# Preparing the next chunk's segment-start marks one chunk ahead in the attention phase's segmented maximum (ScalarE and TensorE sides)

A Trainium2 kernel in raw Bass, reviewed for correctness before it was run.

## The reference

~~~python
import numpy as np
import jax
import jax.numpy as jnp
def _softmax(x, axis=-1):
    return jax.nn.softmax(x, axis=axis)
def _gelu(x):
    return jax.nn.gelu(x, approximate=True)
def _silu(x):
    return jax.nn.silu(x)
def _sigmoid(x):
    return jax.nn.sigmoid(x)
def _layernorm(x, axis=-1, eps=1e-05):
    m = jnp.mean(x, axis=axis, keepdims=True)
    v = jnp.var(x, axis=axis, keepdims=True)
    return (x - m) / jnp.sqrt(v + eps)
def _scatter_add(tgt, idx, src, axis=0):
    return tgt.at[idx].add(src)
def _segment_sum(src, seg, n):
    return jax.ops.segment_sum(src, seg, n)
kernel_name = 'mk_gnn_ffn_d1_gnn_r32_b0f516'
def setup_inputs(seed: int=0):
    np.random.seed(seed)
    _w = jnp.asarray
    def _rec_inputs():
        import jax
        import jax.numpy as jnp
        _gk = jax.random.key(seed)
        x = -8.776e-05 + 1 * jax.random.normal(jax.random.fold_in(_gk, 1), (3125, 256), jnp.float32)
        _s = jax.random.randint(jax.random.fold_in(_gk, 2), (25000,), 0, 3125, jnp.int32)
        _d = jax.random.randint(jax.random.fold_in(_gk, 3), (25000,), 0, 3125, jnp.int32)
        _loop = jnp.arange(3125, dtype=jnp.int32)
        src = jnp.concatenate([_s, _d, _loop])
        dst = jnp.concatenate([_d, _s, _loop])
        _o = jnp.argsort(dst, stable=True)
        src = src[_o]
        dst = dst[_o]
        return (x, src, dst)
    x, src, dst = _rec_inputs()
    def _L0_gnn_setup():
        import jax, jax.numpy as jnp
        import numpy as np
        N = 625
        E = 10000
        HID = 256
        H = 4
        D = HID // H
        FF = 4 * HID
        def _layernorm(x, g, b, eps=1e-05):
            mu = jnp.mean(x, axis=-1, keepdims=True)
            var = jnp.var(x, axis=-1, keepdims=True)
            return (x - mu) * jax.lax.rsqrt(var + eps) * g + b
        def _transformer_conv(x, edge_index, Wq, bq, Wk, bk, Wv, bv, Wskip, bskip):
            src, dst = (edge_index[0], edge_index[1])
            n = x.shape[0]
            q = (x @ Wq + bq).reshape(n, H, D)
            k = (x @ Wk + bk).reshape(n, H, D)
            v = (x @ Wv + bv).reshape(n, H, D)
            qi = q[dst]
            kj = k[src]
            vj = v[src]
            alpha = jnp.sum(qi * kj, axis=-1) / jnp.sqrt(jnp.float32(D))
            m = jax.ops.segment_max(alpha, dst, num_segments=n)
            ex = jnp.exp(alpha - m[dst])
            denom = jax.ops.segment_sum(ex, dst, num_segments=n)
            a = ex / (denom[dst] + 1e-16)
            out = jax.ops.segment_sum(a[..., None] * vj, dst, num_segments=n)
            out = out.reshape(n, H * D)
            return out + x @ Wskip + bskip
        key = jax.random.key(seed)
        ks = jax.random.split(key, 20)
        w = lambda i, sh: jax.random.normal(ks[i], sh, dtype=jnp.float32) * 0.02
        return {'x': jax.random.normal(ks[0], (N, HID), dtype=jnp.float32), 'edge_index': jax.random.randint(ks[1], (2, E), 0, N, dtype=jnp.int64), 'Wq': w(2, (HID, HID)), 'bq': jnp.zeros((HID,), jnp.float32), 'Wk': w(3, (HID, HID)), 'bk': jnp.zeros((HID,), jnp.float32), 'Wv': w(4, (HID, HID)), 'bv': jnp.zeros((HID,), jnp.float32), 'Wskip': w(5, (HID, HID)), 'bskip': jnp.zeros((HID,), jnp.float32), 'ln1_g': jnp.ones((HID,), jnp.float32), 'ln1_b': jnp.zeros((HID,), jnp.float32), 'W1': w(6, (HID, FF)), 'b1': jnp.zeros((FF,), jnp.float32), 'W2': w(7, (FF, HID)), 'b2': jnp.zeros((HID,), jnp.float32), 'ln2_g': jnp.ones((HID,), jnp.float32), 'ln2_b': jnp.zeros((HID,), jnp.float32)}
    _L0_gnn_all = _L0_gnn_setup()
    _L0_gnn_in = {k: v for k, v in _L0_gnn_all.items() if k in ('Wq', 'bq', 'Wk', 'bk', 'Wv', 'bv', 'Wskip', 'bskip', 'ln1_g', 'ln1_b', 'W1', 'b1', 'W2', 'b2', 'ln2_g', 'ln2_b')}
    del _L0_gnn_all
    def _L0_ffn_setup():
        import jax, jax.numpy as jnp
        import numpy as np
        BN_EPS = 0.001
        def _bn(h, g, b, m, v):
            return g * (h - m) * jax.lax.rsqrt(v + BN_EPS) + b
        key = jax.random.key(seed)
        ks = jax.random.split(key, 8)
        B, F, Df = (256, 64, 256)
        E, H, D = (8, 256, 256)
        s1 = 1.0 / np.sqrt(Df)
        s2 = 1.0 / np.sqrt(H)
        return {'x': jax.random.normal(ks[0], (B, F, Df), jnp.float32), 'Wr': jax.random.normal(ks[1], (Df, E), jnp.float32) * s1, 'br': jnp.zeros((E,), jnp.float32), 'W1': jax.random.normal(ks[2], (E, Df, H), jnp.float32) * s1, 'b1': jnp.zeros((E, H), jnp.float32), 'g1': jnp.ones((E, H), jnp.float32), 'be1': jnp.zeros((E, H), jnp.float32), 'm1': jnp.zeros((E, H), jnp.float32), 'v1': jnp.ones((E, H), jnp.float32), 'W2': jax.random.normal(ks[3], (E, H, H), jnp.float32) * s2, 'b2': jnp.zeros((E, H), jnp.float32), 'g2': jnp.ones((E, H), jnp.float32), 'be2': jnp.zeros((E, H), jnp.float32), 'm2': jnp.zeros((E, H), jnp.float32), 'v2': jnp.ones((E, H), jnp.float32), 'Wo': jax.random.normal(ks[4], (E, H, D), jnp.float32) * s2, 'bo': jnp.zeros((E, D), jnp.float32)}
    _L0_ffn_all = _L0_ffn_setup()
    _L0_ffn_in = {k: v for k, v in _L0_ffn_all.items() if k in ('Wr', 'br', 'W1', 'b1', 'g1', 'be1', 'm1', 'v1', 'W2', 'b2', 'g2', 'be2', 'm2', 'v2', 'Wo', 'bo')}
    del _L0_ffn_all
    return {'x': x, 'src': src, 'dst': dst, 'L0_gnn_Wq': _L0_gnn_in['Wq'], 'L0_gnn_bq': _L0_gnn_in['bq'], 'L0_gnn_Wk': _L0_gnn_in['Wk'], 'L0_gnn_bk': _L0_gnn_in['bk'], 'L0_gnn_Wv': _L0_gnn_in['Wv'], 'L0_gnn_bv': _L0_gnn_in['bv'], 'L0_gnn_Wskip': _L0_gnn_in['Wskip'], 'L0_gnn_bskip': _L0_gnn_in['bskip'], 'L0_gnn_ln1_g': _L0_gnn_in['ln1_g'], 'L0_gnn_ln1_b': _L0_gnn_in['ln1_b'], 'L0_gnn_W1': _L0_gnn_in['W1'], 'L0_gnn_b1': _L0_gnn_in['b1'], 'L0_gnn_W2': _L0_gnn_in['W2'], 'L0_gnn_b2': _L0_gnn_in['b2'], 'L0_gnn_ln2_g': _L0_gnn_in['ln2_g'], 'L0_gnn_ln2_b': _L0_gnn_in['ln2_b'], 'L0_ffn_Wr': _L0_ffn_in['Wr'], 'L0_ffn_br': _L0_ffn_in['br'], 'L0_ffn_W1': _L0_ffn_in['W1'], 'L0_ffn_b1': _L0_ffn_in['b1'], 'L0_ffn_g1': _L0_ffn_in['g1'], 'L0_ffn_be1': _L0_ffn_in['be1'], 'L0_ffn_m1': _L0_ffn_in['m1'], 'L0_ffn_v1': _L0_ffn_in['v1'], 'L0_ffn_W2': _L0_ffn_in['W2'], 'L0_ffn_b2': _L0_ffn_in['b2'], 'L0_ffn_g2': _L0_ffn_in['g2'], 'L0_ffn_be2': _L0_ffn_in['be2'], 'L0_ffn_m2': _L0_ffn_in['m2'], 'L0_ffn_v2': _L0_ffn_in['v2'], 'L0_ffn_Wo': _L0_ffn_in['Wo'], 'L0_ffn_bo': _L0_ffn_in['bo']}
def reference(x, src, dst, L0_gnn_Wq, L0_gnn_bq, L0_gnn_Wk, L0_gnn_bk, L0_gnn_Wv, L0_gnn_bv, L0_gnn_Wskip, L0_gnn_bskip, L0_gnn_ln1_g, L0_gnn_ln1_b, L0_gnn_W1, L0_gnn_b1, L0_gnn_W2, L0_gnn_b2, L0_gnn_ln2_g, L0_gnn_ln2_b, L0_ffn_Wr, L0_ffn_br, L0_ffn_W1, L0_ffn_b1, L0_ffn_g1, L0_ffn_be1, L0_ffn_m1, L0_ffn_v1, L0_ffn_W2, L0_ffn_b2, L0_ffn_g2, L0_ffn_be2, L0_ffn_m2, L0_ffn_v2, L0_ffn_Wo, L0_ffn_bo):
    import jax
    import jax.numpy as jnp
    def _L0_gnn_ref(x, edge_index, Wq, bq, Wk, bk, Wv, bv, Wskip, bskip, ln1_g, ln1_b, W1, b1, W2, b2, ln2_g, ln2_b):
        import jax, jax.numpy as jnp
        import numpy as np
        N = 625
        E = 10000
        HID = 256
        H = 4
        D = HID // H
        FF = 4 * HID
        def _layernorm(x, g, b, eps=1e-05):
            mu = jnp.mean(x, axis=-1, keepdims=True)
            var = jnp.var(x, axis=-1, keepdims=True)
            return (x - mu) * jax.lax.rsqrt(var + eps) * g + b
        def _transformer_conv(x, edge_index, Wq, bq, Wk, bk, Wv, bv, Wskip, bskip):
            src, dst = (edge_index[0], edge_index[1])
            n = x.shape[0]
            q = (x @ Wq + bq).reshape(n, H, D)
            k = (x @ Wk + bk).reshape(n, H, D)
            v = (x @ Wv + bv).reshape(n, H, D)
            qi = q[dst]
            kj = k[src]
            vj = v[src]
            alpha = jnp.sum(qi * kj, axis=-1) / jnp.sqrt(jnp.float32(D))
            m = jax.ops.segment_max(alpha, dst, num_segments=n)
            ex = jnp.exp(alpha - m[dst])
            denom = jax.ops.segment_sum(ex, dst, num_segments=n)
            a = ex / (denom[dst] + 1e-16)
            out = jax.ops.segment_sum(a[..., None] * vj, dst, num_segments=n)
            out = out.reshape(n, H * D)
            return out + x @ Wskip + bskip
        x_new = _transformer_conv(x, edge_index, Wq, bq, Wk, bk, Wv, bv, Wskip, bskip)
        h = _layernorm(x + x_new, ln1_g, ln1_b)
        ffn = jax.nn.gelu(h @ W1 + b1, approximate=False) @ W2 + b2
        return _layernorm(h + ffn, ln2_g, ln2_b)
    def _L0_ffn_ref(x, Wr, br, W1, b1, g1, be1, m1, v1, W2, b2, g2, be2, m2, v2, Wo, bo):
        import jax, jax.numpy as jnp
        import numpy as np
        BN_EPS = 0.001
        def _bn(h, g, b, m, v):
            return g * (h - m) * jax.lax.rsqrt(v + BN_EPS) + b
        feat = jnp.mean(x, axis=0)
        w = jax.nn.softmax(feat @ Wr + br, axis=-1)
        h = jnp.einsum('bfd,edh->bfeh', x, W1) + b1
        h = jax.nn.relu(_bn(h, g1, be1, m1, v1))
        h = jnp.einsum('bfeh,ehk->bfek', h, W2) + b2
        h = jax.nn.relu(_bn(h, g2, be2, m2, v2))
        y = jnp.einsum('bfeh,ehd->bfed', h, Wo) + bo
        return jnp.einsum('bfed,fe->bfd', y, w)
    edge_index = jnp.stack([src, dst])
    x = x + _L0_gnn_ref(_layernorm(x, axis=-1), edge_index, L0_gnn_Wq, L0_gnn_bq, L0_gnn_Wk, L0_gnn_bk, L0_gnn_Wv, L0_gnn_bv, L0_gnn_Wskip, L0_gnn_bskip, L0_gnn_ln1_g, L0_gnn_ln1_b, L0_gnn_W1, L0_gnn_b1, L0_gnn_W2, L0_gnn_b2, L0_gnn_ln2_g, L0_gnn_ln2_b)
    x = x + _L0_ffn_ref(_layernorm(x, axis=-1)[None], L0_ffn_Wr, L0_ffn_br, L0_ffn_W1, L0_ffn_b1, L0_ffn_g1, L0_ffn_be1, L0_ffn_m1, L0_ffn_v1, L0_ffn_W2, L0_ffn_b2, L0_ffn_g2, L0_ffn_be2, L0_ffn_m2, L0_ffn_v2, L0_ffn_Wo, L0_ffn_bo)[0]
    return x
_drawn_inputs = setup_inputs
def setup_inputs(seed=0):
    import zlib
    import numpy as np
    out = dict(_drawn_inputs(seed))
    spreads = {'L0_gnn_bq': (0.0, 0.8),
     'L0_gnn_bk': (0.0, 0.8),
     'L0_gnn_bv': (0.0, 0.1),
     'L0_gnn_bskip': (0.0, 0.1),
     'L0_gnn_ln1_g': (1.0, 0.2),
     'L0_gnn_ln1_b': (0.0, 0.1),
     'L0_gnn_b1': (0.0, 0.448),
     'L0_gnn_b2': (0.0, 0.1),
     'L0_gnn_ln2_g': (1.0, 0.2),
     'L0_gnn_ln2_b': (0.0, 0.1),
     'L0_ffn_br': (0.0, 0.45),
     'L0_ffn_b1': (0.0, 0.612),
     'L0_ffn_g1': (1.0, 0.592),
     'L0_ffn_be1': (0.0, 0.626),
     'L0_ffn_m1': (0.0, 0.605),
     'L0_ffn_v1': (1.0, 0.6),
     'L0_ffn_b2': (0.0, 0.439),
     'L0_ffn_g2': (1.0, 0.565),
     'L0_ffn_be2': (0.0, 0.457),
     'L0_ffn_m2': (0.0, 0.45),
     'L0_ffn_v2': (1.0, 0.6),
     'L0_ffn_bo': (0.0, 0.328)}
    factors = {'L0_gnn_Wq': 8.0, 'L0_gnn_Wk': 8.0}
    for name, (base, spread) in spreads.items():
        noise = np.random.default_rng([zlib.crc32(name.encode()), seed]).standard_normal(out[name].shape)
        drawn = base * np.exp(spread * noise) if base else spread * noise
        out[name] = jnp.asarray(drawn.astype(out[name].dtype))
    for name, factor in factors.items():
        out[name] = (out[name] * factor).astype(out[name].dtype)
    return out
~~~

## The kernel before

This version passed the check below.

Parts that the change does not touch are left out, as marked.

~~~python
from contextlib import ExitStack
import concourse.bass as bass
from concourse import mybir
F32 = mybir.dt.float32
BF16 = mybir.dt.bfloat16
F32R = mybir.dt.float32r
I32 = mybir.dt.int32
ALU = mybir.AluOpType
ACT = mybir.ActivationFunctionType
AX = mybir.AxisListType
P = 128
N, HID, E = 3125, 256, 53125
H, D = 4, 64
FF = 4 * HID
NB, BP = 25, 128
NPAD = NB * BP
FULL = N // BP
REST = N - FULL * BP
KC = HID // P
LT = 2
TL = LT * P
TILES = (E + TL - 1) // TL
TG, TP = 2, TILES // 2
STEPS = TILES + NB - 1
CP = 8
C = STEPS // CP
SG, SP_ = 2, STEPS // 2
W = LT * CP
CR = 4
RING = CR * CP
R = H * W
HW_ = D + 1
HALFW = H * HW_
KVW = 2 * HALFW
NEG = -1.0e30
FAR = 8192.0
PV_LAG = CP + 6
SUM_LAG = CP + 8
ADD_LAG = SUM_LAG + 1
LATE = STEPS - SUM_LAG + 1
NQ, NA, NO = 4, 2, 4
FC = FF // P
CW = 4 * BP
CH = [3, 4, 4, 4, 4, 3, 3]
NC = len(CH)
NPT = NC * FC
S_LAG = 2
NE = 8
XP = [(0, 4), (4, 12), (12, 20), (20, NB)]
EV = TP // 16 * 16
PARTS = [(0, REST // 16 * 16), (REST // 16 * 16, REST)]
RC = -(-REST // 8) * 8
SGRP = [(0, 4), (4, 8), (8, 12), (12, 16), (16, 20), (20, NB)]
KVB = 4
QEARLY = 9
NP = 2 * NE
NJ = NE * NC
LATE_X = {(0, 0): NC - 2, (0, 1): NC - 2, (3, 0): NC - 1, (3, 1): NC - 1}
LATE_R = {2: NC - 2, 5: NC - 1}
NBA = NB - CH[-1] - CH[-2]
BIAS = NC + 2
LG_AT = [g + 2 * (g >= NC - 2) for g in range(NC)]
LG_DONE = (NC, NC + 4)
LN_EPS = 1e-5
BN_EPS = 1e-3
SCALE = float(D) ** -0.5
def held(eng, turn):
    eng.sem_inc(turn, 1)
def project(nc, ctx, io, keep):
    c = ExitStack()
    with c:
        def sb(name, shape, dt=F32):
            return c.enter_context(nc.sbuf_tensor(name, shape, dt))
        def pb(name, shape):
            return c.enter_context(nc.psum_tensor(name, shape, F32))
        def sem(name):
            return ctx.enter_context(nc.semaphore(name))
# ... lines 78 to 131 left out
        s_srcI, s_dstR, s_edge = sem("s_srcI"), sem("s_dstR"), sem("s_edge")
        ident, iotaF, iotaP, one = keep["ident"], keep["iotaF"], keep["iotaP"], keep["one"]
        ones = keep["ones"]
        acc, wqs, bqs, onesr = keep["acc"], keep["wqs"], keep["bqs"], keep["onesr"]
# ... lines 136 to 141 left out
        PART = TG * TL
        LAST = (TP - 1) * PART
# ... lines 144 to 147 left out
        AT_COUNT, AT_TILES, AT_TABLES, AT_ROWS = 4, 6, 15, 17
        AT_RECORDS, AT_FIRSTS, AT_INDEX, AT_RELATIVE, AT_PLACES, AT_ENDS = 2, 5, 7, 13, 16, 18
# ... lines 150 to 262 left out
        def _(pe):
            def rows(t):
# ... lines 265 to 267 left out
                for k in range(KC):
                    last = nc.tensor.transpose(psT[t % 2][:, k * P:(k + 1) * P], xn[:, t % 4, k * P:(k + 1) * P], ident[:, :])
                last.then_inc(s_tr, 1)
            def products(t):
# ... lines 272 to 281 left out
            for t in range(NB):
# ... lines 283 to 297 left out
                if t == AT_TABLES:
                    pe.wait_ge(s_mins, 3 * LT)
                    for k in range(3):
                        for l in range(LT):
                            for g in range(SG):
                                a = drel[:, g, l * P:(l + 1) * P] if k == 1 else grec[:, g, k * TL + l * P:k * TL + (l + 1) * P]
                                at = l * STEPS + g * SP_
                                last = nc.tensor.transpose(psX[k][:, at:at + SP_], a, ident[0:SP_, 0:SP_])
                    last.then_inc(s_tabpe, 1)
                if t == AT_ROWS:
                    pe.wait_ge(s_srcI, 2)
                    pe.wait_ge(s_dstR, 3)
                    for k, ps in ((0, psX[2]), (1, psX[0]), (2, psX[1])):
                        for l in range(LT):
                            for g in range(SG):
                                at = l * STEPS + g * SP_
                                last = nc.tensor.matmul(ps[0:1, at:at + SP_], mins[:, k, l, g:g + 1], ident[0:SP_, 0:SP_],
                                                        start=True, stop=True)
                    last.then_inc(s_tabpe, 1)
        @block.vector
        def _(dve):
# ... lines 319 to 322 left out
            dve.wait_ge(s_const, 3)
            nc.vector.tensor_scalar(ident[:, :], iotaF[:, :], iotaP[:, 0:1], None, ALU.is_equal).then_inc(s_const, 1)
            def stats(t):
                nc.vector.bn_stats(st[:, t, :], xs[:, t, :]).then_inc(s_st, 1)
# ... lines 327 to 384 left out
            def query_rows():
                dve.wait_ge(s_wqs, 32)
                for k in range(KC):
                    a = HID + k * P
                    nc.vector.tensor_tensor(wqs[:, k, a:a + P], wqs[:, k, a:a + P], ident[:, :], ALU.add)
                dve.wait_ge(s_bqs, 64)
                nc.vector.tensor_copy(bqs[:, :], bqf[:, :]).then_inc(s_const, 1)
# ... lines 392 to 454 left out
(V_ALPHA, V_F1, V_CARRY, V_INH, V_CIN, V_F2, V_B1, V_BACK, V_IV, V_FD, V_FMIN, V_OH0, V_NEXT, V_BIN, V_G,
 V_DIFF, V_FAC) = range(1, 18)
NV = 17
(T_IN, T_TAIL, T_CARRY, T_HEAD, T_IV, T_OUT, T_FAC) = range(1, 8)
NT = 7
def attend(nc, ctx, io, keep):
    c = ExitStack()
    with c:
        def sb(name, shape, dt=F32):
            return c.enter_context(nc.sbuf_tensor(name, shape, dt))
        def pb(name, shape):
            return c.enter_context(nc.psum_tensor(name, shape, F32))
        def sem(name):
            return ctx.enter_context(nc.semaphore(name))
        ident, iotaF, iotaP, one = keep["ident"], keep["iotaF"], keep["iotaP"], keep["one"]
        q3, acc, brow = keep["q3"], keep["acc"], keep["brow"]
        wqs, bqs, onesr = keep["wqs"], keep["bqs"], keep["onesr"]
        s_kvo, s_drel = keep["s_kvo"], keep["s_drel"]
        dstR, valN = keep["dstR"], keep["valN"]
        ring = sb("ring", [P, W, CR + 1, HALFW])
        stc = sb("stc", [P, 2, H, W])
        ohT = [sb(f"ohT{b}", [BP, W * P], BF16) for b in range(2)]
        noh = sb("noh", [BP, CR])
# ... lines 478 to 480 left out
        alpha = sb("alpha", [P, 2, H, W])
        alm = sb("alm", [P, H, W])
        dif = sb("dif", [P, H, W])
        nrow = sb("nrow", [R, P])
# ... lines 485 to 493 left out
        inh = sb("inh", [1, H, W])
        fd = sb("fd", [1, H])
        fm = sb("fm", [1, H])
        fx = sb("fx", [1, H])
        fac = sb("fac", [BP, H])
        qst = sb("qst", [BP, 2, 2 * HID])
        psQ = [pb(f"psQ{b}", [P, 512]) for b in range(NQ)]
        psA = [pb(f"psA{b}", [P, 512]) for b in range(NA)]
        psM = pb("psM", [P, 512])
        psR = pb("psR", [P, 512])
        tails = psR[0:1, 0:H * (W + 1)].rearrange("p (h w) -> p h w", h=H)
        heads = psR[0:1, 256:256 + H * (W + 1)].rearrange("p (h w) -> p h w", h=H)
        GM = 264
        s_set = sem("s_set")
        s_stc = sem("s_stc")
        s_kv = [sem(f"s_kv{k}") for k in range(CP)]
        s_bc = [sem(f"s_bc{b}") for b in range(2)]
        s_oht, s_noh = sem("s_oht"), sem("s_noh")
        s_qe, s_prod, s_alpha = sem("s_qe"), sem("s_prod"), sem("s_alpha")
        s_mv, s_mp = sem("s_maxv"), sem("s_maxp")
        s_nrow, s_exp, s_fx, s_resc = sem("s_nrow"), sem("s_exp"), sem("s_fx"), sem("s_rescaled")
        s_pvd = sem("s_pv_dve")
        s_pv, s_oh, s_ohp, s_agg, s_acc = sem("s_pv"), sem("s_oh"), sem("s_oh_pool"), sem("s_agg"), sem("s_acc")
        s_qp, s_qhi, s_qr1, s_qmid, s_qlo = sem("s_qp"), sem("s_qhi"), sem("s_qr1"), sem("s_qmid"), sem("s_qlo")
        s_qres, s_zero = sem("s_qres"), sem("s_zero")
        s_reso = [sem(f"s_reso{b}") for b in range(2)]
        s_w1, s_row, s_hvd, s_res = sem("t_w1"), sem("t_row"), sem("t_hvd"), sem("t_res")
        keep.update(s_w1=s_w1, s_row=s_row, s_hvd=s_hvd, s_res=s_res)
        res_v = io["res"].rearrange("(t p) d -> p t d", p=BP)
        drel_row = io["drel"].rearrange("s l -> (s l)")
        block = c.enter_context(nc.Block())
        def walk(at):
            for place in range(STEPS + ADD_LAG):
                at(place // RING, place % RING, place < RING)
        def live(i, j, fresh, lag=0):
            return 0 <= RING * i + j - lag < STEPS
        def staged(i, j, fresh):
            return live(i, j - j % CP, fresh, CP)
        def onehot(b, k):
            if b < STEPS - NO:
                return oh[:, b % RING % NO, k, :]
            n = b - (STEPS - NO)
            return prod[:, n // 2, (n % 2) * LT * BP + k * BP:(n % 2) * LT * BP + (k + 1) * BP]
        def shared(i, j):
            return RING * i + j >= STEPS
        @block.sync
        def _(sp):
            def fetch(cc, par, fresh):
                if not fresh:
                    sp.wait_ge(s_qe, CP * (cc - 1))
                    sp.wait_ge(s_noh, cc - 1)
                sp.dma_start(ohT[par][:, :], drel_row[bass.ds(cc * (W * P), W * P)].partition_broadcast(BP)
                             ).then_inc(s_bc[par], 16)
            def store(t):
                sp.wait_ge(s_qres, t + 1)
                sp.dma_start(res_v[:, t, :], qst[:, t % 2, HID:2 * HID]).then_inc(s_reso[t % 2], 16)
            sp.wait_ge(s_drel, 16)
            fetch(0, 0, True)
            fetch(1, 1, True)
            for t in range(QEARLY + CP):
                store(t)
            fetch(2, 0, False)
            for t in range(QEARLY + CP, NB):
                store(t)
            fetch(3, 1, False)
            sp.wait_ge(s_qp, NB)
            for b in range(2):
                sp.wait_ge(s_reso[b], 16 * len(range(b, NB, 2)))
            sp.dma_start(wqs[:, :, :].rearrange("p k (t d) -> p (k t) d", d=HID)[:, 0:CH[0], :], res_v[:, 0:CH[0], :]).then_inc(s_res, 16)
            sp.dma_start(keep["gf"][:, :, :].rearrange("p (k q) n -> p k (q n)", k=KC),
                         io["L0_gnn_W1"].rearrange("(k p) n -> p k n", p=P)).then_inc(s_w1, 16)
            for n, a in (("g1b", "ln1_g"), ("be1", "ln1_b")):
                sp.dma_start(keep[n][:, :], io["L0_gnn_" + a].partition_broadcast(BP)).then_inc(s_row, 16)
            sp.dma_start(keep["b2f"][0:2, :], io["L0_gnn_b2"].partition_broadcast(2)).then_inc(s_row, 16)
            sp.dma_start(keep["b1r"][:, :], io["L0_gnn_b1"].rearrange("(c p) -> c p", p=P)).then_inc(s_row, 16)
            sp.dma_start(io["roots"].rearrange("l (q b) -> q l b", b=16), keep["vf"][:, :, :]).then_inc(s_hvd, 16)
            for cc in range(CR, C):
                fetch(cc, cc % 2, False)
            for b in range(2):
                sp.wait_ge(s_reso[b], 16 * len(range(b, NB, 2)))
        @block.gpsimd
        def _(pool):
            def at(i, j, fresh):
                if not live(i, j, fresh):
                    return
                step = RING * i + j
                if fresh and j == 0:
                    for b in range(KVB):
                        pool.wait_ge(s_kvo[b], 16 * len(range(b, NB, KVB)))
                if not (fresh and j < CP):
                    pool.wait_ge(s_prod, step - CP + 1)
                if not (fresh and j < RING - CP):
                    pool.wait_ge(s_agg, step - (RING - CP) + 1)
                for k in range(LT):
                    nc.gpsimd.indirect_dma_start(
                        out=ring[:, LT * (j % CP) + k, j // CP:j // CP + 2, :].rearrange("p t e -> p (t e)"),
                        out_offset=None, in_=io["kv"],
                        in_offset=bass.IndirectOffsetOnAxis(ap=keep["srcI"][:, LT * step + k:LT * step + k + 1], axis=0)
                    ).then_inc(s_kv[j % CP], 16)
            walk(at)
            for b in range(LATE, STEPS):
                if b < STEPS - NO:
                    pool.wait_ge(s_agg, b - NO + 1)
                else:
                    pool.wait_ge(s_alpha, STEPS)
                for k in range(LT):
                    last = nc.gpsimd.tensor_scalar(onehot(b, k), iotaF[:, 0:BP], dstR[:, LT * b + k:LT * b + k + 1],
                                                   None, ALU.is_equal)
                last.then_inc(s_ohp, 1)
        @block.scalar
        def _(act):
            def project_out(t):
                act.wait_ge(s_qp, t + 1)
                if t >= 2:
                    act.wait_ge(s_qlo, t - 1)
                    act.wait_ge(s_reso[t % 2], 16 * (t // 2))
                nc.scalar.activation(qst[:, t % 2, :], psA[t % NA][:, :], ACT.Copy).then_inc(s_qres, 1)
                act.wait_ge(s_qres, t + 1)
                nc.scalar.activation(q3[:, 0, t, :], qst[:, t % 2, 0:HID], ACT.Copy).then_inc(s_qhi, 1)
                nc.scalar.activation(acc[:, t, 0:HID].rearrange("p (k n) -> p k n", k=KC),
                                     iotaF[:, :].unsqueeze(1).broadcast_to([P, KC, P]), ACT.Copy, scale=0.0).then_inc(s_zero, 1)
                act.wait_ge(s_qr1, t + 1)
                nc.scalar.activation(q3[:, 1, t, :], qst[:, t % 2, 0:HID], ACT.Copy).then_inc(s_qmid, 1)
            def starts(m, par):
                nc.scalar.activation(stc[:, par, :, :], keep["startN"][:, bass.ds(W * m, W)].unsqueeze(1).broadcast_to([P, H, W]),
                                     ACT.Copy).then_inc(s_stc, 1)
            for t in range(QEARLY):
                project_out(t)
            def at(i, j, fresh):
                if fresh and QEARLY + j < NB:
                    project_out(QEARLY + j)
                m = CR * i + j // CP - 1
                jj = j % CP
                if staged(i, j, fresh):
                    if jj == 0:
                        starts(m, (j // CP - 1) % 2)
                        act.wait_ge(s_mp, NT * m + T_IN)
                        nc.scalar.activation(nrow[:, 0:P], psM[0:R, P:2 * P], ACT.Copy).then_inc(s_nrow, 1)
                    if jj == 6:
                        act.wait_ge(s_mv, NV * m + V_FMIN)
                        nc.scalar.activation(fx[:, :], fm[:, :], ACT.Exp, scale=SCALE).then_inc(s_fx, 1)
                        act.wait_ge(s_mv, NV * m + V_DIFF)
                        out = ring[:, :, (j // CP - 1) % CR, :].rearrange("p w (h e) -> p h w e", h=H)[:, :, :, D]
                        nc.scalar.activation(out, dif[:, :, :], ACT.Exp, scale=SCALE).then_inc(s_exp, 1)
                if live(i, j, fresh, PV_LAG):
                    sj = (j - PV_LAG) % RING
                    bc = CR * i + (j - PV_LAG) // CP
                    act.wait_ge(s_exp, bc + 1)
                    for k in range(LT if shared(i, j) is False else 1):
                        for h in range(H):
                            row = ring[:, LT * (sj % CP) + k, sj // CP, h * HW_:(h + 1) * HW_]
                            last = nc.scalar.activation(row[:, 0:D], row[:, 0:D], ACT.Copy, scale=row[:, D:HW_])
                    last.then_inc(s_pv, 1)
            walk(at)
        @block.tensor
        def _(pe):
            def expand(i, j, fresh):
                step, cc, par, jj = RING * i + j, CR * i + j // CP, j // CP % 2, j % CP
                if jj == 0:
                    pe.wait_ge(s_oht, cc + 1)
                if fresh and j < NB:
                    pe.wait_ge(s_qlo, j + 1)
                if not (fresh and j < NQ):
                    pe.wait_ge(s_prod, step - NQ + 1)
                blk = nc.tensor.value_load(brow[0:1, bass.ds(step, 1)], min_val=0, max_val=NB - 1)
                for k in range(LT):
                    w = LT * jj + k
                    for part in range(3):
                        last = nc.tensor.matmul(psQ[j % NQ][:, k * HID:(k + 1) * HID], ohT[par][:, w * P:(w + 1) * P],
                                                q3[:, part, bass.ds(blk, 1), :].rearrange("p a d -> p (a d)"),
                                                start=(part == 0), stop=(part == 2))
                last.then_inc(s_qe, 1)
            def rest(i, j, fresh):
                m = CR * i + j // CP - 1
                mpar = (j // CP - 1) % 2
                jj = j % CP if staged(i, j, fresh) else None
                if live(i, j, fresh, SUM_LAG):
                    b = RING * i + j - SUM_LAG
                    sj = (j - SUM_LAG) % RING
                    pe.wait_ge(s_pv, b + 1)
                    if b >= STEPS - PV_LAG:
                        pe.wait_ge(s_pvd, b - (STEPS - PV_LAG) + 1)
                    if b < LATE:
                        pe.wait_ge(s_oh, b + 1)
                    else:
                        pe.wait_ge(s_ohp, b - LATE + 1)
                    if fresh and j == SUM_LAG:
                        pe.wait_ge(s_qres, NB)
                    if not (fresh and j < SUM_LAG + NA):
                        pe.wait_ge(s_acc, b - NA + 1)
                    for k in range(LT):
                        last = nc.tensor.matmul(psA[sj % NA][0:BP, 0:HALFW], onehot(b, k),
                                                ring[:, LT * (sj % CP) + k, sj // CP, :], start=(k == 0), stop=(k == LT - 1))
                    last.then_inc(s_agg, 1)
                if jj == 0:
                    pe.wait_ge(s_mv, NV * m + V_ALPHA)
                    pe.wait_ge(s_stc, m + 1)
                    nc.tensor.transpose(psM[0:R, 0:P], alm[:, :, :].rearrange("p h w -> p (h w)"), ident[:, :])
                    nc.tensor.transpose(psM[0:R, P:2 * P], stc[:, mpar, :, :].rearrange("p h w -> p (h w)"),
                                        ident[:, :]).then_inc(s_mp, 1)
                if jj == 1:
                    pe.wait_ge(s_mv, NV * m + V_F1)
                    nc.tensor.matmul(tails[:, :, 1:W + 1], F1[:, P - 1:P], ident[0:R, 0:R], start=True, stop=True).then_inc(s_mp, 1)
                if jj == 2:
                    pe.wait_ge(s_mv, NV * m + V_INH)
                    nc.tensor.matmul(psR[0:R, 128:129], inh[:, :, :].rearrange("p h w -> p (h w)"), one[0:1, 0:1],
                                     start=True, stop=True).then_inc(s_mp, 1)
                if jj == 3:
                    pe.wait_ge(s_mv, NV * m + V_B1)
                    nc.tensor.matmul(heads[:, :, 0:W], B1[:, 0:1], ident[0:R, 0:R], start=True, stop=True).then_inc(s_mp, 1)
                if jj == 4:
                    pe.wait_ge(s_mv, NV * m + V_FD)
                    nc.tensor.matmul(psR[0:R, 384:385], iv[:, :, :].rearrange("p h w -> p (h w)"), one[0:1, 0:1],
                                     start=True, stop=True).then_inc(s_mp, 1)
                if jj == 5:
                    pe.wait_ge(s_mv, NV * m + V_G)
                    nc.tensor.transpose(psM[:, GM:GM + R], Gm[:, :], ident[0:R, 0:R]).then_inc(s_mp, 1)
                if jj == 6:
                    pe.wait_ge(s_fx, m + 1)
                    pe.wait_ge(s_mv, NV * m + V_DIFF)
                    nc.tensor.matmul(psM[0:BP, 400:400 + H], oh0[:, :], fx[:, :], start=True, stop=True).then_inc(s_mp, 1)
            def project(t):
                if t >= NA:
                    pe.wait_ge(s_qres, t - NA + 1)
                for k in range(KC):
                    nc.tensor.matmul(psA[t % NA][:, :], acc[:, t, k * P:(k + 1) * P], wqs[:, k, :], start=(k == 0), stop=False)
                nc.tensor.matmul(psA[t % NA][:, :], onesr[:, :], bqs[:, :], start=False, stop=True).then_inc(s_qp, 1)
            for t in range(QEARLY):
                project(t)
            def at(i, j, fresh):
                if live(i, j, fresh):
                    expand(i, j, fresh)
                if fresh and QEARLY + j < NB:
                    project(QEARLY + j)
                if j > 0:
                    rest(i, j - 1, fresh)
                elif not fresh:
                    rest(i - 1, RING - 1, False)
            walk(at)
        @block.vector
        def _(dve):
            nc.vector.memset(psM[0:R, 2 * P:2 * P + 1], 0.0).then_inc(s_set, 1)
            nc.vector.memset(tails, NEG).then_inc(s_set, 1)
            nc.vector.memset(heads, NEG).then_inc(s_set, 1)
            dve.wait_ge(s_set, 3)
            def build(turn, cc, q):
                dve.wait_ge(s_bc[q % 2], 16 * turn + 16)
                nc.vector.tensor_scalar(ohT[q % 2][:, :], ohT[q % 2][:, :], iotaP[0:BP, 0:1], None, ALU.is_equal).then_inc(s_oht, 1)
                dve.wait_ge(s_oht, cc + 1)
                nc.vector.tensor_scalar(noh[:, q:q + 1], ohT[q % 2][:, 0:1], -1.0, 1.0, ALU.mult, ALU.add).then_inc(s_noh, 1)
            def remainder(t):
                dve.wait_ge(s_qhi, t + 1)
                nc.vector.tensor_tensor(qst[:, t % 2, 0:HID], qst[:, t % 2, 0:HID], q3[:, 0, t, :], ALU.subtract).then_inc(s_qr1, 1)
            def lowest(t):
                dve.wait_ge(s_qmid, t + 1)
                nc.vector.tensor_tensor(q3[:, 2, t, :], qst[:, t % 2, 0:HID], q3[:, 1, t, :], ALU.subtract).then_inc(s_qlo, 1)
            remainder(0)
            remainder(1)
            lowest(0)
            build(0, 0, 0)
            for t in range(2, QEARLY):
                remainder(t)
                lowest(t - 1)
            def maximum(i, j, part):
                m = CR * i + j // CP - 1
                mpar = (j // CP - 1) % 2
                mv, mp = NV * m, NT * m
                at = (j % CP, part)
                def seen(n):
                    dve.wait_ge(s_mv, mv + n)
                if at == (0, 0):
                    dve.wait_ge(s_alpha, CP * m + CP)
                    nc.vector.tensor_tensor(alm[:, :, :], alpha[:, mpar, :, :],
                                            valN[:, bass.ds(W * m, W)].unsqueeze(1).broadcast_to([P, H, W]), ALU.add).then_inc(s_mv, 1)
                if at == (1, 0):
                    dve.wait_ge(s_mp, mp + T_IN)
                    dve.wait_ge(s_nrow, m + 1)
                    nc.vector.tensor_tensor_scan(out=F1[:, :], data0=nrow[:, 0:P], data1=psM[0:R, 0:P], initial=NEG,
                                                 op0=ALU.add, op1=ALU.max).then_inc(s_mv, 1)
                if at == (2, 1):
                    dve.wait_ge(s_mp, mp + T_TAIL)
                    nc.vector.tensor_tensor_scan(out=carry[:, :, :].rearrange("p h w -> p (h w)"),
                                                 data0=keep["fwd"][:, bass.ds(m, 1), :, :].rearrange("p c h w -> p (c h w)"),
                                                 data1=tails.rearrange("p h w -> p (h w)"),
                                                 initial=NEG, op0=ALU.add, op1=ALU.max).then_inc(s_mv, 1)
                if at == (2, 2):
                    seen(V_CARRY)
                    nc.vector.tensor_copy(inh[:, :, :], carry[:, :, 0:W]).then_inc(s_mv, 1)
                if at == (3, 0):
                    dve.wait_ge(s_mp, mp + T_CARRY)
                    nc.vector.tensor_copy(cin[:, :], psR[0:R, 128:129]).then_inc(s_mv, 1)
                if at == (3, 1):
                    seen(V_CIN)
                    nc.vector.tensor_tensor_scan(out=F2[:, :], data0=nrow[:, 0:P], data1=psM[0:R, 0:P], initial=cin[:, 0:1],
                                                 op0=ALU.add, op1=ALU.max).then_inc(s_mv, 1)
                if at == (3, 2):
                    seen(V_F2)
                    nc.vector.tensor_tensor_scan(out=B1[:, ::-1], data0=psM[0:R, P + 1:2 * P + 1][:, ::-1], data1=F2[:, ::-1], initial=NEG,
                                                 op0=ALU.add, op1=ALU.max).then_inc(s_mv, 1)
                if at == (4, 1):
                    dve.wait_ge(s_mp, mp + T_HEAD)
                    nc.vector.tensor_tensor_scan(out=back[:, :, :].rearrange("p h w -> p (h w)")[:, ::-1],
                                                 data0=keep["bwd"][:, bass.ds(m, 1), :, :].rearrange("p c h w -> p (c h w)"),
                                                 data1=heads.rearrange("p h w -> p (h w)")[:, ::-1],
                                                 initial=NEG, op0=ALU.add, op1=ALU.max).then_inc(s_mv, 1)
                if at == (4, 2):
                    seen(V_BACK)
                    nc.vector.tensor_tensor(iv[:, :, :], back[:, :, 1:W + 1],
                                            keep["nxt"][:, bass.ds(m, 1), :].broadcast_to([1, H, W]), ALU.add).then_inc(s_mv, 1)
                    nc.vector.tensor_tensor(fd[:, :], tails[:, :, 0], back[:, :, 0], ALU.subtract).then_inc(s_mv, 1)
                if at == (5, 0):
                    seen(V_FD)
                    nc.vector.tensor_scalar(fm[:, :], fd[:, :], 0.0, None, ALU.min).then_inc(s_mv, 1)
                    nc.vector.tensor_scalar(oh0[:, :], iotaF[0:1, 0:BP], dstR[0:1, bass.ds(W * m, 1)], None,
                                            ALU.is_equal).then_inc(s_mv, 1)
                    dve.wait_ge(s_mp, mp + T_IV)
                    nc.vector.tensor_copy(tails[:, :, 0], carry[:, :, W]).then_inc(s_mv, 1)
                    nc.vector.tensor_copy(bin_[:, :], psR[0:R, 384:385]).then_inc(s_mv, 1)
                if at == (5, 1):
                    seen(V_BIN)
                    nc.vector.tensor_tensor_scan(out=Gm[:, ::-1], data0=psM[0:R, P + 1:2 * P + 1][:, ::-1], data1=F2[:, ::-1],
                                                 initial=bin_[:, 0:1], op0=ALU.add, op1=ALU.max).then_inc(s_mv, 1)
                if at == (6, 0):
                    dve.wait_ge(s_mp, mp + T_OUT)
                    nc.vector.tensor_tensor(dif[:, :, :], alm[:, :, :], psM[:, GM:GM + R].rearrange("p (h w) -> p h w", h=H),
                                            ALU.subtract).then_inc(s_mv, 1)
                if at == (7, 0):
                    dve.wait_ge(s_mp, mp + T_FAC)
                    at_noh = (j // CP - 1) % CR
                    nc.vector.tensor_scalar(fac[:, :], psM[0:BP, 400:400 + H], noh[:, at_noh:at_noh + 1], None,
                                            ALU.add).then_inc(s_mv, 1)
            def at(i, j, fresh):
                step = RING * i + j
                cc, q, jj = CR * i + j // CP, j // CP, j % CP
                now = staged(i, j, fresh)
                if live(i, j, fresh, ADD_LAG):
                    b = step - ADD_LAG
                    blk = nc.vector.value_load(brow[0:1, bass.ds(b, 1)], min_val=0, max_val=NB - 1)
                if live(i, j, fresh):
                    dve.wait_ge(s_kv[jj], 16 * LT * (cc + 1))
                    dve.wait_ge(s_qe, step + 1)
                    if not (fresh and j < 2):
                        dve.wait_ge(s_alpha, step - 1)
                    nc.vector.tensor_tensor(prod[:, j % 2, :].rearrange("p (k d) -> p k d", k=LT),
                                            psQ[j % NQ][:, :].rearrange("p (k d) -> p k d", k=LT),
                                            ring[:, LT * jj:LT * jj + LT, q + 1, 0:HID], ALU.mult).then_inc(s_prod, 1)
                if now:
                    maximum(i, j, 0)
                if shared(i, j) and live(i, j, fresh, PV_LAG):
                    bp = step - PV_LAG
                    sp_ = (j - PV_LAG) % RING
                    dve.wait_ge(s_exp, bp // CP + 1)
                    row = ring[:, LT * (sp_ % CP) + 1, sp_ // CP, :].rearrange("p (h e) -> p h e", h=H)
                    nc.vector.tensor_tensor(row[:, :, 0:D], row[:, :, 0:D], row[:, :, D:HW_].broadcast_to([P, H, D]),
                                            ALU.mult).then_inc(s_pvd, 1)
# ... lines 849 to 880 left out
                if (j - ADD_LAG + 1) % CP == 0 and live(i, j, fresh, ADD_LAG - 1):
                    br = step - ADD_LAG + 1
                    m = CR * i + (j - ADD_LAG + 1) // CP
                    blk = nc.vector.value_load(brow[0:1, bass.ds(br, 1)], min_val=0, max_val=NB - 1)
                    dve.wait_ge(s_mv, NV * m + V_FAC)
                    if fresh and j < ADD_LAG:
                        dve.wait_ge(s_zero, NB)
# ... lines 888 to 892 left out
def tail(nc, ctx, io, keep):
    c = ExitStack()
    with c:
        def sb(name, shape, dt=F32):
            return c.enter_context(nc.sbuf_tensor(name, shape, dt))
        def pb(name, shape):
            return c.enter_context(nc.psum_tensor(name, shape, F32))
        def sem(name):
            return ctx.enter_context(nc.semaphore(name))
        ident, iotaF, iotaP, acc, scT = keep["ident"], keep["iotaF"], keep["iotaP"], keep["acc"], keep["scT"]
        xh = sb("xh", [P, KC, NPAD], F32R)
        xl = sb("xl", [P, KC, NPAD], F32R)
# ... lines 905 to 985 left out
        T_USES = [("T", 0, 0), ("T", 0, 1), ("b1",)]
# ... lines 987 to 993 left out
        TX_USES = [u for u in T_USES if u[0] in "TX"]
        TD_USES = [u for u in T_USES if u[0] not in "TX"]
        O_USES = [("S", g, b) for g in range(NC) for b in range(len(banks(g)))]
        NS = len(O_USES)
# ... lines 998 to 1001 left out
        F_USES = [("F", p, 0) for p in range(NPT)] + [("L1", 0, m) for m in range(KC)]
        LOWS = list(F_USES)
# ... lines 1004 to 1236 left out
        def _(pe):
# ... lines 1238 to 1254 left out
            def columns(kind, g, k):
# ... lines 1256 to 1258 left out
                for u in range(size(g)):
                    last = nc.tensor.transpose(psT[:, u * BP:(u + 1) * BP], src[:, u, k * P:(k + 1) * P], ident[0:BP, 0:BP])
                last.then_inc(s_pt, 1)
            def router(g):
# ... lines 1263 to 1275 left out
            def weights_across(g):
                bank_free(("wT", g))
                for u in range(size(g)):
                    last = nc.tensor.transpose(psT[0:NE, u * BP:(u + 1) * BP], wt[:, first(g) + u, :], ident[0:BP, 0:BP])
                last.then_inc(s_pt, 1)
            def hidden_first(p):
# ... lines 1282 to 1366 left out
            def keep_busy(n):
                for _ in range(n):
                    nc.tensor.matmul(psF[3][:, :].rearrange("p (a n) -> p a n", a=4), ident[:, :],
                                     iotaF[:, :].unsqueeze(1).broadcast_to([P, 4, P]), start=True, stop=True)
            keep_busy(7)
# ... lines 1372 to 1374 left out
            pe.wait_ge(s_row, 64)
            nc.tensor.transpose(psT[:, 0:FC], b1r[:, :], ident[0:FC, 0:FC]).then_inc(s_pt, 1)
            keep_busy(2)
            for p in range(NPT):
# ... lines 1379 to 1384 left out
                if m == 4 and g == 1:
                    bank_free(("sc",))
                    pe.wait_ge(s_sc, 6)
                    for k in range(4):
                        last = nc.tensor.transpose(psT[:, k * NP:(k + 1) * NP], sc[:, k, :], ident[0:NP, 0:NP])
                    last.then_inc(s_pt, 1)
                if m in (5, 6) and g + 1 < NC:
# ... lines 1392 to 1665 left out
def build(nc, io):
    io = dict(io)
    io["kv"] = nc.dram_tensor("kv_rows", [NPAD, KVW], F32, kind="Internal").ap()
    io["roots"] = nc.dram_tensor("variance_roots", [2, NE * HID], F32, kind="Internal").ap()
    io["res"] = nc.dram_tensor("residual", [NPAD, HID], F32, kind="Internal").ap()
    io["rec"] = nc.dram_tensor("tile_records", [TILES, 3 * TL], F32, kind="Internal").ap()
    io["drel"] = nc.dram_tensor("step_destinations", [STEPS, TL], BF16, kind="Internal").ap()
    with ExitStack() as ctx:
        keep = {}
        def sb(stack, name, shape, dt=F32):
            keep[name] = stack.enter_context(nc.sbuf_tensor("k_" + name, shape, dt))
        sb(ctx, "ident", [P, P])
        sb(ctx, "iotaF", [P, P])
        sb(ctx, "iotaP", [P, 1])
# ... lines 1680 to 1706 left out
_INS = ["x", "src", "dst"] + ["L0_gnn_" + n for n in (
    "Wq", "bq", "Wk", "bk", "Wv", "bv", "Wskip", "bskip", "ln1_g", "ln1_b", "W1", "b1", "W2", "b2", "ln2_g", "ln2_b")] + [
    "L0_ffn_" + n for n in ("Wr", "br", "W1", "b1", "g1", "be1", "m1", "v1", "W2", "b2", "g2", "be2", "m2", "v2", "Wo", "bo")]
def kernel(**inputs):
# ... lines 1711 to 1716 left out
    for name in _INS:
        a = _np.ascontiguousarray(inputs[name])
        arrays[f"in_{name}"] = a
        io[name] = nc.dram_tensor(f"in_{name}", a.shape, _mybir.dt.from_np(a.dtype), kind="ExternalInput").ap()
    io["out"] = nc.dram_tensor("out_0", (N, HID), _mybir.dt.float32, kind="ExternalOutput").ap()
# ... lines 1722 to 1725 left out
~~~

## The change

The per-chunk segmented maximum needs a transposed copy of the chunk's start marks, both in PSUM and in `nrow`. The change takes that work off the head of each chunk's chain. ScalarE fills `stc` for chunk m+1 during chunk m, and TensorE transposes it through the new `marks` helper at sub-step 6 of chunk m, once the last scan over the old marks is finished. At the head of chunk m+1, ScalarE copies the marks to `nrow` as soon as the previous chunk's factor has been read, so only the `alm` transpose remains there. Chunk 0 keeps the old sequence.

~~~diff
--- before.py
+++ after.py
@@ -625,11 +625,16 @@
                 m = CR * i + j // CP - 1
                 jj = j % CP
                 if staged(i, j, fresh):
                     if jj == 0:
-                        starts(m, (j // CP - 1) % 2)
-                        act.wait_ge(s_mp, NT * m + T_IN)
+                        if m == 0:
+                            starts(0, 0)
+                            act.wait_ge(s_mp, T_IN)
+                        else:
+                            act.wait_ge(s_mv, NV * (m - 1) + V_FAC)
                         nc.scalar.activation(nrow[:, 0:P], psM[0:R, P:2 * P], ACT.Copy).then_inc(s_nrow, 1)
+                        if m + 1 < C:
+                            starts(m + 1, (m + 1) % 2)
                     if jj == 6:
                         act.wait_ge(s_mv, NV * m + V_FMIN)
                         nc.scalar.activation(fx[:, :], fm[:, :], ACT.Exp, scale=SCALE).then_inc(s_fx, 1)
                         act.wait_ge(s_mv, NV * m + V_DIFF)
@@ -662,11 +667,13 @@
                         last = nc.tensor.matmul(psQ[j % NQ][:, k * HID:(k + 1) * HID], ohT[par][:, w * P:(w + 1) * P],
                                                 q3[:, part, bass.ds(blk, 1), :].rearrange("p a d -> p (a d)"),
                                                 start=(part == 0), stop=(part == 2))
                 last.then_inc(s_qe, 1)
+            def marks(m):
+                pe.wait_ge(s_stc, m + 1)
+                nc.tensor.transpose(psM[0:R, P:2 * P], stc[:, m % 2, :, :].rearrange("p h w -> p (h w)"), ident[:, :])
             def rest(i, j, fresh):
                 m = CR * i + j // CP - 1
-                mpar = (j // CP - 1) % 2
                 jj = j % CP if staged(i, j, fresh) else None
                 if live(i, j, fresh, SUM_LAG):
                     b = RING * i + j - SUM_LAG
                     sj = (j - SUM_LAG) % RING
@@ -686,12 +693,13 @@
                                                 ring[:, LT * (sj % CP) + k, sj // CP, :], start=(k == 0), stop=(k == LT - 1))
                     last.then_inc(s_agg, 1)
                 if jj == 0:
                     pe.wait_ge(s_mv, NV * m + V_ALPHA)
-                    pe.wait_ge(s_stc, m + 1)
-                    nc.tensor.transpose(psM[0:R, 0:P], alm[:, :, :].rearrange("p h w -> p (h w)"), ident[:, :])
-                    nc.tensor.transpose(psM[0:R, P:2 * P], stc[:, mpar, :, :].rearrange("p h w -> p (h w)"),
-                                        ident[:, :]).then_inc(s_mp, 1)
+                    if m == 0:
+                        marks(0)
+                    else:
+                        pe.wait_ge(s_nrow, m + 1)
+                    nc.tensor.transpose(psM[0:R, 0:P], alm[:, :, :].rearrange("p h w -> p (h w)"), ident[:, :]).then_inc(s_mp, 1)
                 if jj == 1:
                     pe.wait_ge(s_mv, NV * m + V_F1)
                     nc.tensor.matmul(tails[:, :, 1:W + 1], F1[:, P - 1:P], ident[0:R, 0:R], start=True, stop=True).then_inc(s_mp, 1)
                 if jj == 2:
@@ -708,10 +716,12 @@
                 if jj == 5:
                     pe.wait_ge(s_mv, NV * m + V_G)
                     nc.tensor.transpose(psM[:, GM:GM + R], Gm[:, :], ident[0:R, 0:R]).then_inc(s_mp, 1)
                 if jj == 6:
+                    pe.wait_ge(s_mv, NV * m + V_DIFF)
+                    if m + 1 < C:
+                        marks(m + 1)
                     pe.wait_ge(s_fx, m + 1)
-                    pe.wait_ge(s_mv, NV * m + V_DIFF)
                     nc.tensor.matmul(psM[0:BP, 400:400 + H], oh0[:, :], fx[:, :], start=True, stop=True).then_inc(s_mp, 1)
             def project(t):
                 if t >= NA:
                     pe.wait_ge(s_qres, t - NA + 1)
~~~

## The check

The check is the build for the chip, then a run in the instruction-level simulator with its race detector on. The run must end, and the outputs must be finite and agree with the reference within bounds. The ways it can end:

A. it passes
B. a data race: two accesses to the same memory (SBUF, PSUM or DRAM) that nothing orders, a PSUM bank conflict among them
C. a semaphore race: a wait that different increments can meet, or an increment or clear that is not ordered with a wait and can change what the wait sees
D. deadlock or hang: instructions wait on each other for ever, whether the build finds the cycle, the simulator stops, or the run times out
E. NaN or inf turns up in an output or on the way
F. wrong values: finite, but they differ from the reference by more than the check allows
G. a read of memory that was never written or still holds another tile's data, or an access out of bounds
H. the build refuses the kernel: no space, an operand or instruction that the hardware rules do not allow, or a check of the builder such as low-precision accumulation
I. the chip stops the program with an error

## The review, before the run

The constants are STEPS = 208 + 24 = 232, CP = 8, C = 29, R = 64, NV = 17 and NT = 7. `walk` uses Python integers, so `m == 0` and `m + 1 < C` are decided at build time. Chunk m is staged at places 8(m+1) to 8(m+1)+7. TensorE runs `rest` for a place one place later.

**Marks in `psM[0:R, P:2 * P]`.** This region deserves the least trust, because it is now rewritten inside the previous chunk.
- The old readers in chunk m are the ScalarE copy to `nrow` and the reversed scans B1 and G on VectorE.
- `marks(m + 1)` follows `pe.wait_ge(s_mv, NV * m + V_DIFF)`. V_DIFF is 16, B1 is 7 and G is 15, so both scans are finished. F1 waited for `s_nrow`, so the copy is finished too.
- The next reader is ScalarE, behind `act.wait_ge(s_mv, NV * (m - 1) + V_FAC)`. That `fac` instruction waits for T_FAC, which TensorE increments on the `oh0`/`fx` matmul issued after `marks`. TensorE completes matmuls in order, and the old pair of transposes already relied on one increment on the second.

**Other columns of the bank.** The later `start=True` matmul at columns 400 to 403 clears written-bits but not data, as the Trainium skill's PSUM page states. Nothing in `psM` accumulates. Column 256, preset to zero, lies outside the transpose's columns 128 to 255. The `GM` columns 264 to 327 are separate as well.

**Bank conflicts on `psM`.**
- During `marks` and the `fx` matmul, VectorE has finished `dif`, and its next access waits for T_FAC.
- During the ScalarE copy, `fac` has been read. TensorE's next write, the `alm` transpose, waits for `s_nrow` ≥ m+1, and VectorE's F1 waits for it too.
- For m = 0, ScalarE waits for T_IN, which follows both transposes.

**`stc` reuse.** `starts(m + 1)` overwrites the parity last read by `marks(m - 1)`. That transpose precedes T_FAC of chunk m−2, and ScalarE has already waited for V_FAC of chunk m−1. For m = 1, `marks(0)` precedes T_IN of chunk 0, which ScalarE awaited. The old `(j // CP - 1) % 2` equals m % 2 because CR = 4 is even.

**`nrow` reuse.** F1 and F2 of chunk m−1 come before its V_FAC, so the new copy cannot overtake them.

**Counts.**
- `s_mp` still receives seven increments per chunk: the first moved to the `alm` transpose and `marks` adds none.
- `s_stc` receives 1 + 28 = 29 increments, and the largest wait is 29.
- `s_nrow` receives 29, one per chunk.
- `s_mv` is unchanged, and every increment comes from VectorE in order.

**Deadlock.**
- ScalarE at place 8m+8 needs `fac` of chunk m−1, which VectorE issues at place 8m+7.
- That needs TensorE's walk place 8m+7, which needs `s_stc` ≥ m+1 from ScalarE's place 8m, and `fx` from place 8m+6.
- TensorE's new wait on `s_nrow` is at walk place 8m+9 and needs ScalarE's place 8m+8.
- Every edge goes to earlier work. At m = 1, ScalarE is past its last `project_out`, at place 15.
- At the end, chunk 28 skips both the next `starts` and the next `marks`, and its `fac` at place 239 lies inside the 249 places walked.

**Lost side effects of the old T_IN wait on ScalarE.** The exponentials still wait for V_DIFF of their own chunk. The value scaling at places 8m+8 to 8m+13 belongs to chunk m−1, whose exponentials are done. Nothing else relied on that wait.

**Order at sub-step 6.** `fx` is still waited for before its matmul, and V_OH0 = 12 is covered by V_DIFF = 16.

**Bounds, shapes and numerics.** `startN` is read at most at W·28 to W·29, as before, and the old code read it without a wait in this phase. The operand shapes are unchanged, `mpar` has no remaining use in `rest`, and the arithmetic is identical.

Chances: A 94%, B 2%, C 0.5%, D 1.5%, E 0.3%, F 1%, G 0.3%, H 0.3%, I 0.1%.

Forecast: A

## The result

The version passed the check. It also gave the right result on a Trainium2 chip.

## An earlier try

An earlier version of this change failed with a data race:

~~~text
PsumBankConflict: PSUM bank conflict (core 0): DVE READ(psM) and the earlier Activation READ(psM) both use PSUM bank 6, partitions 0-31, and nothing orders them: the earlier instruction is Activation instruction #237 and engine DVE is only synchronized with Activation instructions through #219. Two engines may not access one 2048-byte PSUM bank within the same 32-partition quadrant at the same time, reads included and whether or not their bytes overlap (here partitions 0-63 on Activation and 0-127 on DVE): the bank is one single-ported RAM per partition and the hardware does not arbitrate. On trn2 the NEFF runs to completion and NRT reports TRAINIUM_NC_ERROR_TYPE_PSUM_COLLISION (NRT_EXEC_COMPLETED_WITH_ERR, code 1004), a colliding read can return corrupted data and a colliding Activation or DVE write is mostly dropped; measured for every pairing of a PE write, an Activation read or write and a DVE read or write in one block, clean across quadrants and across banks. Order the two with a semaphore wait, or put them on different banks. (neuron-cc's scheduler fences such pairs, in a pass concourse does not run; Tile serializes the accesses to each PSUM bank.)
[cut]
~~~

From that version to this one:

~~~diff
--- before.py
+++ after.py
@@ -624,19 +624,19 @@
                     project_out(QEARLY + j)
                 m = CR * i + j // CP - 1
                 jj = j % CP
                 if staged(i, j, fresh):
                     if jj == 0:
                         if m == 0:
                             starts(0, 0)
                             act.wait_ge(s_mp, T_IN)
                         else:
-                            act.wait_ge(s_mp, NT * (m - 1) + T_FAC)
+                            act.wait_ge(s_mv, NV * (m - 1) + V_FAC)
                         nc.scalar.activation(nrow[:, 0:P], psM[0:R, P:2 * P], ACT.Copy).then_inc(s_nrow, 1)
                         if m + 1 < C:
                             starts(m + 1, (m + 1) % 2)
                     if jj == 6:
                         act.wait_ge(s_mv, NV * m + V_FMIN)
                         nc.scalar.activation(fx[:, :], fm[:, :], ACT.Exp, scale=SCALE).then_inc(s_fx, 1)
                         act.wait_ge(s_mv, NV * m + V_DIFF)
                         out = ring[:, :, (j // CP - 1) % CR, :].rearrange("p w (h e) -> p h w e", h=H)[:, :, :, D]
                         nc.scalar.activation(out, dif[:, :, :], ACT.Exp, scale=SCALE).then_inc(s_exp, 1)
~~~

## Which parts matter

Each of these was run through the same check:

- the change without its part at lines 629 to 632 (from `starts(m, (j // CP - 1) % 2)`) of the kernel before: deadlocked ("DeadlockException: Deadlock detected! / simulate(): machine quiescent with 28 timeline(s) still parked — deadlock: /   core 0 I-1124: parked on SemWait { wait: SyncWait { sync_type: semaphore, id: 157, ant_name: Some("s_prod"), wait_mode: sem_ge_imm, wait_value: Some(17), wait_reg: None }, receive_overhead_ns: 8 }")
- the change without its part at lines 712 to 713 (from `pe.wait_ge(s_fx, m + 1)`) of the kernel before: gave wrong values ("output 0 (3125, 256): relative error 6.442e-02 (under 2e-2 is asked for); farthest at (2876, 53): 2.442251205444336 for -0.19837629795074463")

## Why

The change moves the marks transpose out of chunk m's head and into the previous chunk. The order of every reader and writer of the `psM` bank therefore has to be checked again. Four places carry the risk.

**ScalarE copy against VectorE's `fac` read.** At the head of chunk m, ScalarE reads `psM[0:R, P:2 * P]`. VectorE's last read of that bank for chunk m−1 is `fac`, from `psM[0:BP, 400:400 + H]`. The columns differ, but bank and quadrants are shared. The line that orders them is `act.wait_ge(s_mv, NV * (m - 1) + V_FAC)`.

The earlier try had `act.wait_ge(s_mp, NT * (m - 1) + T_FAC)` there. That shows that TensorE's matmul is done, not that `fac` has read its result, and the same increment releases `fac`, so both reads start from one event. It failed with a PSUM bank conflict between a DVE read and an Activation read. The message gives partitions 0-127 on DVE, which fits `fac` and `dif`. `dif` of chunk m−1 precedes T_FAC, and `dif` of chunk m follows `s_nrow` through F1, so the code leaves `fac`. The old wait on T_IN of the same chunk had covered this, because the `alm` transpose waits for V_ALPHA, which VectorE raises after `fac`.

**TensorE's early `marks(m + 1)` against VectorE.** `pe.wait_ge(s_mv, NV * m + V_DIFF)` now stands before `marks`. V_DIFF = 16 covers the B1 and G scans, which read the old marks, and `dif`, which reads the same bank. VectorE's next read of the bank waits for T_FAC, raised after `marks`. With that wait left after `marks`, TensorE could write the bank during `dif` (not run).

**TensorE's `alm` transpose against the copy.** `pe.wait_ge(s_nrow, m + 1)` holds the transpose until ScalarE's copy is done. This makes the two engine parts a pair. With the ScalarE part left out, the run deadlocked.

- In the printed code, ScalarE's copy for m = 1 would wait for `NT * m + T_IN`. TensorE raises that only after waiting for the `s_nrow` increment of the same copy, so this is a cycle.
- The message names a waiter on `s_prod` at 17, so product 16 was never completed, and the machine stopped before that cycle: TensorE's `s_nrow` wait comes behind V_ALPHA of chunk 1, which VectorE raises after product 16.
- In code order, TensorE's `marks(1)` is in its walk place 15 and waits for `s_stc` at 2. The old ScalarE code issues `starts(1, 1)` only in its place 16, behind `project_out(24)` of place 15. VectorE's `fac` of chunk 0, in its place 15, waits for TensorE's T_FAC.
- What would close that earlier cycle is `project_out(24)` waiting for `s_qr1` at 25 from VectorE. The call that raises it is in lines left out, so this part is an inference. The `s_prod` waiter fits Pool at step 24 and is a consequence.

The change avoids both by issuing `starts(m + 1, (m + 1) % 2)` at the head of chunk m and, from chunk 1 on, by no longer waiting for T_IN.

**The marks reaching the right chunk.** For each chunk after chunk 0, only the `marks` call at sub-step 6 of the chunk before refreshes the columns. Without that part the run ended with a relative error of 6.442e-02. By the code, every chunk then copied and scanned chunk 0's marks. No wait is broken by that, so the fault appears only in the numbers.

The counts hold: `s_mp` gets seven per chunk, and `s_stc` and `s_nrow` reach 29. The runs do not settle the margin of each remaining wait or the speed of the new order.

## On a chip

This version also gave the right result on a Trainium2 chip. The check's race detector reports PSUM bank accesses that nothing orders, as in the earlier try, and this version passed it; the Trainium skill's PSUM page says the hardware does not arbitrate such accesses and that data can be wrong near the overlap even without the error. Here the safety rests on the semaphore waits in the code, and one good chip run would not by itself prove them complete.

## The review in hindsight

The forecast was right, and its deciding step was the line "During the ScalarE copy, `fac` has been read." The review judged `psM` by bank across all three engines and took V_FAC as the wait that closes ScalarE against VectorE, without weighing T_FAC in its place. The earlier try, which waited for T_FAC there, failed at that point.

The deadlock part placed the waiters and holders it named by walk place, including `s_stc` ≥ m+1 coming from ScalarE's place 8m. The run without the ScalarE part shows that the TensorE part cannot stand without it; it does not separate the early `starts` from the dropped T_IN wait.

One point is split over two parts of the review. The order at sub-step 6 was closed with "`fx` is still waited for before its matmul", without saying in that place that the moved V_DIFF wait is what protects `dif` from the `marks` write. The bank section does cover it.

## What to carry to other kernels

When work on a shared PSUM bank is moved earlier, list every engine's next and last access to the whole bank, not only to the moved columns. A wait on the producer that released a reader does not cover the reader; wait on the reader's own completion, as V_FAC replaced T_FAC here, or on something that follows it, as the old wait on T_IN did. When a handshake changes direction, change both engines together and look for any ring of waits, through two engines or more, that would hold each other. A refresh that is left out can break no wait at all; here the comparison with the reference showed it.
